# A change to a kernel

A Trainium2 kernel in raw Bass. Each change is traced through the code before it is run; then its result is given, and at the end why.

## The inputs

From the reference program:

~~~python
kernel_name = 'mk_macaron_d1_jaxref_r8_5e8370'
_drawn_inputs = setup_inputs
def setup_inputs(seed: int=0):
    np.random.seed(seed)
    _w = jnp.asarray
    def _L0_attn_setup():
        import jax, jax.numpy as jnp
        import numpy as np
        B, T, D, H = (4, 256, 128, 16)
        E = D // H
        DH = D // 4
        key = jax.random.key(seed)
        ks = jax.random.split(key, 9)
        s = D ** (-0.5)
        return {'x': jax.random.normal(ks[0], (B, T, D), jnp.float32), 'q_w': jax.random.normal(ks[1], (D, D), jnp.float32) * s, 'k_w': jax.random.normal(ks[2], (D, D), jnp.float32) * s, 'v_w': jax.random.normal(ks[3], (D, D), jnp.float32) * s, 'o_w': jax.random.normal(ks[4], (D, D), jnp.float32) * s, 'cs_w1': jax.random.normal(ks[5], (DH, D), jnp.float32) * s, 'cs_b1': jnp.zeros((DH,), jnp.float32), 'cs_w2': jax.random.normal(ks[6], (H, DH), jnp.float32) * DH ** (-0.5), 'cs_b2': jnp.zeros((H,), jnp.float32), 'decay_params': jax.random.normal(ks[7], (H, E), jnp.float32) + 3.0}
    _L0_attn_in = _L0_attn_setup()
    def _L0_ffn_setup():
        import jax, jax.numpy as jnp
        import numpy as np
        def _binarize(w):
            alpha = jax.lax.stop_gradient(jnp.mean(jnp.abs(w), axis=1, keepdims=True))
            bw = alpha * jnp.sign(w)
            return w + jax.lax.stop_gradient(bw - w)
        key = jax.random.key(seed)
        k1, k2, k3, k4, k5 = jax.random.split(key, 5)
        D, H = (128, 512)
        x = jax.random.normal(k1, (64, 196, D), dtype=jnp.float32)
        w1 = jax.random.normal(k2, (H, D), dtype=jnp.float32) * 0.02
        b1 = jax.random.normal(k3, (H,), dtype=jnp.float32) * 0.02
        w2 = jax.random.normal(k4, (D, H), dtype=jnp.float32) * 0.02
        b2 = jax.random.normal(k5, (D,), dtype=jnp.float32) * 0.02
        return {'x': x, 'w1': w1, 'b1': b1, 'w2': w2, 'b2': b2}
    _L0_ffn_in = _L0_ffn_setup()
    _d = {'L0_attn_x': _L0_attn_in['x'], 'L0_attn_q_w': _L0_attn_in['q_w'], 'L0_attn_k_w': _L0_attn_in['k_w'], 'L0_attn_v_w': _L0_attn_in['v_w'], 'L0_attn_o_w': _L0_attn_in['o_w'], 'L0_attn_cs_w1': _L0_attn_in['cs_w1'], 'L0_attn_cs_b1': _L0_attn_in['cs_b1'], 'L0_attn_cs_w2': _L0_attn_in['cs_w2'], 'L0_attn_cs_b2': _L0_attn_in['cs_b2'], 'L0_attn_decay_params': _L0_attn_in['decay_params'], 'L0_ffn_w1': _L0_ffn_in['w1'], 'L0_ffn_b1': _L0_ffn_in['b1'], 'L0_ffn_w2': _L0_ffn_in['w2'], 'L0_ffn_b2': _L0_ffn_in['b2']}
    _x0 = _d['L0_attn_x']
    _d['L0_attn_x'] = jax.random.normal(jax.random.fold_in(jax.random.key(seed), 1), (32, 256, 128), dtype=_x0.dtype)
    del _x0
    return _d
def setup_inputs(seed=0):
    import zlib
    import numpy as np
    out = dict(_drawn_inputs(seed))
    spreads = {'L0_attn_cs_b1': (0.0, 0.419), 'L0_attn_cs_b2': (0.0, 0.1)}
    factors = {'L0_ffn_b1': 8.0, 'L0_ffn_b2': 4.233}
    for name, (base, spread) in spreads.items():
        noise = np.random.default_rng([zlib.crc32(name.encode()), seed]).standard_normal(out[name].shape)
        drawn = base * np.exp(spread * noise) if base else spread * noise
        out[name] = jnp.asarray(drawn.astype(out[name].dtype))
    for name, factor in factors.items():
        out[name] = (out[name] * factor).astype(out[name].dtype)
    return out
~~~

## The kernel

This version passes the check below. Parts that the changes do not touch are left out, as marked.

~~~python
from contextlib import ExitStack
import concourse.bass as bass
from concourse import mybir
F32 = mybir.dt.float32
F32R = mybir.dt.float32r
ALU = mybir.AluOpType
ACT = mybir.ActivationFunctionType
AX_X = mybir.AxisListType.X
P = 128
BANK = 512
EPS = 1e-5
LAM_MAX = 0.9995
def macaron(nc, x, q_w, k_w, v_w, o_w, cs_w1, cs_b1, cs_w2, cs_b2, decay, w1, b1, w2, b2, out):
    SEQS, T, D = x.shape
    HEADS, E = decay.shape
    DH = cs_w1.shape[0]
    HID = w1.shape[0]
    TOKENS = SEQS * T
    BLK = 2 * BANK
    TILES = BLK // P
    NB = TOKENS // BLK
    NJ = HID // P
    assert D == P and HEADS * E == P and BLK % T == 0 and NB % 2 == 0 and NB >= 4 and NJ % 2 == 0 and E % 4 == 0
    LAG = 3
    DOWN_LAG = 3
    NP = 4
    WORK_FFN = (0, NB * (NJ + E))
    WORK_ATTN = NB * NJ
    TURN_ATTN = 2 * NB + 1
    TURN_FFN2 = TURN_ATTN + 5 + 7 * (NB - 1) + 2
    def turn_ffn(phase, n, what):
        if isinstance(n, int) and n == NB - 1 and what == "out":
            return (TURN_ATTN + 1, TURN_FFN2 + 2 * n)[phase]
        return (1, TURN_FFN2)[phase] + 2 * n + {"in": 0, "out": 1}[what]
    TURN_LAST = TURN_FFN2 + 2 * NB - 1
    def turn_first(what):
        return TURN_ATTN + {"q": -1, "k": 0, "v": 2, "c1": 3, "c2": 4}[what]
    def turn_attn(n, what, last=False):
        order = ["in", "out"] if last else ["in", "q", "k", "v", "out", "c1", "c2"]
        return TURN_ATTN + 5 + 7 * n + order.index(what)
    with ExitStack() as ctx:
        def sb(name, shape, dt=F32):
            return ctx.enter_context(nc.sbuf_tensor(name, shape, dt))
        def sem(name):
            return ctx.enter_context(nc.semaphore(name))
        turn = ctx.enter_context(nc.psum_tensor("turn", [P, BLK], F32))
        work = ctx.enter_context(nc.psum_tensor("work", [P, 2, BLK], F32))
        acc = ctx.enter_context(nc.psum_tensor("acc", [P, BLK], F32))
        x_res = sb("x_res", [P, NB * TILES, D])
        xn = sb("xn", [P, 2, TILES, D])
        bn = sb("bn", [P, 2, TILES, 6])
        neg_mean = sb("neg_mean", [P, 2, TILES])
        neg_mean_rstd = sb("neg_mean_rstd", [P, 2, TILES])
        diff = sb("diff", [P, 2, TILES])
        var_eps = sb("var_eps", [P, 2, TILES])
        rstd = sb("rstd", [P, 2, TILES])
# ... lines 57 to 104 left out
        x_load = [sem("x_load_0"), sem("x_load_1")]
# ... lines 106 to 109 left out
        consts = sem("consts")
        prep_dve = sem("prep_dve")
        prep_act = sem("prep_act")
        prep_pe = sem("prep_pe")
        bn_done = sem("bn_done")
        stats_done = sem("stats_done")
        moment_step = sem("moment_step")
        rstd_done = sem("rstd_done")
        shift_done = sem("shift_done")
        xn_done = sem("xn_done")
        turn_filled = sem("turn_filled")
        turn_drained = sem("turn_drained")
        xT_hi_done = sem("xT_hi_done")
        work_filled = sem("work_filled")
        work_drained = sem("work_drained")
        act_hi_done = sem("act_hi_done")
# ... lines 126 to 138 left out
        HALVES = [slice(0, BANK), slice(BANK, BLK)]
        def blocks(eng, body):
            body(0, 0, True, False)
            with eng.Fori(0, (NB - 4) // 2) as i:
                body(i * 2 + 1, 1, False, False)
                body(i * 2 + 2, 0, False, False)
            for n in range(NB - 3, NB):
                body(n, n % 2, False, n == NB - 1)
        block = ctx.enter_context(nc.Block())
        @block.sync
        def _(sp):
            for n in range(NB):
                if n >= 2:
                    sp.wait_ge(x_load[n % 2], 16 * (n // 2))
                sp.dma_start(x_res[:, n * TILES:(n + 1) * TILES, :],
                             x_dram[:, n * TILES:(n + 1) * TILES, :]).then_inc(x_load[n % 2], 16)
            for n in range(NB):
                sp.wait_ge(turn_drained, (turn_ffn(1, n + 1, "out") if n < NB - 1 else TURN_LAST) + 1)
                if n >= 2:
                    sp.wait_ge(x_store[n % 2], 16 * (n // 2))
                sp.dma_start(out_dram[:, n * TILES:(n + 1) * TILES, :],
                             x_res[:, n * TILES:(n + 1) * TILES, :]).then_inc(x_store[n % 2], 16)
            sp.wait_ge(x_store[0], 16 * (NB // 2))
            sp.wait_ge(x_store[1], 16 * (NB // 2))
        @block.gpsimd
        def _(pool):
            nc.gpsimd.memset(minus_half[:], -0.5).then_inc(consts, 1)
            nc.gpsimd.memset(ident[:], 0.0).then_inc(consts, 1)
            pool.wait_ge(consts, 2)
            nc.gpsimd.affine_select(out=ident[:], in_=ident[:], compare_op=ALU.not_equal, fill=1.0, base=0,
                                    pattern=[[-1, P]], channel_multiplier=1).then_inc(consts, 1)
            pool.wait_ge(consts, 3)
            def inverse_std(g, par, for_act=False):
                pool.wait_ge(stats_done, g + 1)
                nc.gpsimd.tensor_tensor(rstd[:, par, :], var_eps[:, par, :], minus_half[:],
                                        ALU.pow).then_inc(rstd_done, 1)
                if for_act:
                    pool.wait_ge(rstd_done, g + 1)
                    nc.gpsimd.tensor_tensor(neg_mean_rstd[:, par, :], neg_mean[:, par, :], rstd[:, par, :],
                                            ALU.mult).then_inc(shift_done, 1)
            inverse_std(0, 0)
            inverse_std(1, 1)
            def ffn(phase):
                def body(n, par, first, last):
                    for j in range(NJ - 1):
                        pool.wait_ge((act_hi_done, dve_hi_done)[j % 2], (phase * NB + n) * (NJ // 2) + j // 2 + 1)
                        nc.gpsimd.tensor_tensor(gelu_lo[:, j, :], gelu[:, j, :], gelu_hi[:, j, :].bitcast(F32),
                                                ALU.subtract).then_inc(pool_lo_done, 1)
                        if j == 1 and not (phase == 1 and isinstance(n, int) and n + 2 >= NB):
                            inverse_std(2 * phase * NB + n + 2, par)
                blocks(pool, body)
            def attn(n, par, first, last):
                for f in range(E):
                    if f == 4:
                        inverse_std(NB + n + 2, par, True)
                    s = n * E + f
                    pool.wait_ge(work_drained, WORK_ATTN + s + 1)
                    if f == 0:
                        pool.wait_ge(turn_drained, (turn_first("q") if first else turn_attn(n - 1, "q")) + 1)
                    if not (first and f < NP):
                        pool.wait_ge(qS_used, s - NP + 1)
                    nc.gpsimd.tensor_tensor(qS[:, f % NP, :], qT[:, par, :], state[:, f % NP, :],
                                            ALU.mult).then_inc(qS_done, 1)
            ffn(0)
            blocks(pool, attn)
            ffn(1)
        @block.scalar
        def _(act):
# ... lines 207 to 215 left out
            for m, (dst, src) in enumerate(loads):
                act.dma_start(dst, src).then_inc(w_ffn_load if m < N_FFN_LOADS else w_attn_load, 16)
            def prep_ffn():
                act.wait_ge(consts, 1)
# ... lines 220 to 233 left out
            def prep_attn():
                act.wait_ge(w_attn_load, 16 * (N_LOADS - N_FFN_LOADS))
                nc.scalar.activation(decay_tanh[:], decay_sb[:], ACT.Tanh, scale=0.5).then_inc(decay_tanh_done, 1)
                nc.scalar.mul(cs_b2_half[:], cs_b2_sb[:], 0.5).then_inc(prep_act, 1)
                act.wait_ge(prep_pe, 2)
                nc.scalar.copy(projT[:].rearrange("p a b -> p (a b)"), acc[:, 0:4 * P]).then_inc(prep_act, 1)
                nc.scalar.copy(v_wT[:].rearrange("p (f h) -> p f h", h=HEADS),
                               acc[:, 2 * P:3 * P].rearrange("p (h f) -> p f h", f=E)).then_inc(prep_act, 1)
                nc.scalar.copy(cs_w1T[:], acc[:, BANK:BANK + DH]).then_inc(prep_act, 1)
                nc.scalar.copy(cs_w2T[:], acc[0:DH, BANK + P:BANK + 2 * P]).then_inc(prep_act, 1)
            def prep_out():
                act.wait_ge(prep_pe, 3)
                nc.scalar.copy(o_wT[:].rearrange("p a b -> p (a b)"), acc[:]).then_inc(prep_act, 1)
                act.wait_ge(prep_dve, PREP_DVE)
            def split_hi(use, par):
                act.wait_ge(turn_filled, use + 1)
                nc.scalar.copy(xT_hi[:, par, :], turn[:]).then_inc(xT_hi_done, 1)
            def keep_xT(use):
                act.wait_ge(turn_filled, use + 1)
                nc.scalar.copy(xT[:], turn[:]).then_inc(turn_drained, 1)
            def result(par, read, count, scale, bias):
                act.wait_ge(read, count)
                if scale is None:
                    nc.scalar.copy(yT[:, par, :], acc[:]).then_inc(yT_done, 1)
                else:
                    nc.scalar.activation(yT[:, par, :], acc[:], ACT.Identity, bias=bias,
                                         scale=scale).then_inc(yT_done, 1)
            def ffn(phase):
                def body(n, par, first, last):
                    for j in range(NJ):
                        s = WORK_FFN[phase] + n * NJ + j
                        act.wait_ge(work_filled, s + 1)
                        if not (phase == 0 and first):
                            act.wait_ge(gelu_used, (phase * NB + n - 1) * NJ + j + 1)
                        nc.scalar.activation(gelu[:, j, :], work[:, j % 2, :], ACT.Gelu,
                                             bias=b1_sb[:, j:j + 1], scale=alpha1[:, j:j + 1]
                                             ).then_inc(work_drained, 1)
                        if phase == 0 and first and j == 0:
                            prep_out()
                        if j == 2 and not first:
                            result(1 - par, gelu_used, (phase * NB + n) * NJ, alpha2_half[:, 0:1], b2_half[:, 0:1])
                        if j % 2 == 0:
                            act.wait_ge(work_drained, s + 1)
                            nc.scalar.copy(gelu_hi[:, j, :], gelu[:, j, :]).then_inc(act_hi_done, 1)
                        if j == 1 and not (phase == 1 and last):
                            use = turn_ffn(phase, n, "in")
                            if last:
                                keep_xT(use)
                            else:
                                split_hi(use, 1 - par)
                        if phase == 0 and last and j >= 2:
                            project(("q", "k")[j - 2], turn_first(("q", "k")[j - 2]), 0, None)
                blocks(act, body)
                if phase == 0:
                    project("v", turn_first("v"), 0, None)
                    project("c1", turn_first("c1"), 0, None)
                result(1, gelu_used, (phase + 1) * NB * NJ, alpha2_half[:, 0:1], b2_half[:, 0:1])
                if phase == 0:
                    project("c2", turn_first("c2"), 0, None)
            def project(what, use, par, n):
                act.wait_ge(turn_filled, use + 1)
                if what == "q":
                    if n is not None and not (isinstance(n, int) and n == 0):
                        act.wait_ge(qS_done, n * E)
                    nc.scalar.copy(qT[:, par, :], turn[:]).then_inc(turn_drained, 1)
                elif what == "k":
                    if n is not None and not (isinstance(n, int) and n == 0):
                        act.wait_ge(kv_done, n * E)
                    nc.scalar.copy(kT[:, par, :], turn[:]).then_inc(turn_drained, 1)
                elif what == "v":
                    for a in (0, 1):
                        ins = nc.scalar.copy(v_parts[0:P // 2, par, a, :], turn[a * P // 2:(a + 1) * P // 2, :])
                    ins.then_inc(v_hi_done, 1)
                elif what == "c1":
                    if n is not None:
                        act.wait_ge(lam_step, 2 * n + 2)
                    nc.scalar.activation(c1, turn[0:DH, :], ACT.Tanh, bias=cs_b1_sb[:, 0:1]
                                         ).then_inc(turn_drained, 1)
                elif what == "c2":
                    nc.scalar.activation(c2[:], turn[:], ACT.Tanh, bias=cs_b2_half[:, 0:1], scale=0.5
                                         ).then_inc(turn_drained, 1)
                    act.wait_ge(turn_drained, use + 1)
                    nc.scalar.activation(c2[:], c2[:], ACT.Identity, bias=lam_base[:, 0:1],
                                         scale=lam_scale[:, 0:1]).then_inc(decay_done, 1)
            def normalise(g, n, par):
                for t in range(TILES):
                    m = n * TILES + t
                    src = x_res[:, m:m + 1, :] if isinstance(m, int) else x_res[:, bass.ds(m, 1), :]
                    ins = nc.scalar.activation(xn[:, par, t, :], src, ACT.Identity,
                                               bias=neg_mean_rstd[:, par, t:t + 1], scale=rstd[:, par, t:t + 1])
                ins.then_inc(xn_done, 1)
            def attn(n, par, first, last):
                for f in range(E):
                    if f == 0:
                        use = turn_attn(n, "in", last)
                        if last:
                            split_hi(use, 1 - par)
                        else:
                            keep_xT(use)
                    if f == 3 and not first:
                        result(1 - par, qS_used, n * E, None, None)
                    if f == 4:
                        act.wait_ge(shift_done, n + 1)
                        act.wait_ge(consts, 3)
                        normalise(NB + n + 2, n + 2 - (NB if isinstance(n, int) and n + 2 >= NB else 0), par)
                    if not last:
                        for at, what in ((1, "q"), (2, "k"), (3, "v"), (5, "c1"), (6, "c2")):
                            if f == at:
                                project(what, turn_attn(n, what), 1 - par, n)
            prep_ffn()
            split_hi(0, 0)
# ... lines 345 to 350 left out
        def _(dve):
            step = [0]
            def prep(ins, wait=True):
                ins.then_inc(prep_dve, 1)
                step[0] += 1
                if wait:
                    dve.wait_ge(prep_dve, step[0])
            def prep_signs():
                dve.wait_ge(w_ffn_load, 16 * N_FFN_LOADS)
                w12 = qS[:, 0, :]
                prep(nc.vector.tensor_scalar(neg12, w12, 0.0, None, ALU.is_lt))
                prep(nc.vector.scalar_tensor_tensor(sign12, w12, 0.0, neg12, ALU.is_gt, ALU.subtract))
            def prep_picks():
                dve.wait_ge(consts, 3)
                for f in range(E):
                    src = ident[:].rearrange("p (h e) -> p h e", e=E)[:, :, f:f + 1].broadcast_to([P, HEADS, E])
                    prep(nc.vector.tensor_copy(pick[:, f, :].rearrange("p (h e) -> p h e", e=E), src), False)
                for g in range(E // 2):
                    hi, lo = (ident[:, o + g * HEADS:o + (g + 1) * HEADS].rearrange("p (h a) -> p h a", a=1)
                              .broadcast_to([P, HEADS, E]) for o in (0, P // 2))
                    prep(nc.vector.tensor_tensor(pick_v[:, g, :].rearrange("p (h e) -> p h e", e=E), hi, lo,
                                                 ALU.add), False)
            def prep_rest():
                prep(nc.vector.tensor_scalar(b2_half[:], b2_sb[:], 0.5, None, ALU.mult), False)
                dve.wait_ge(decay_tanh_done, 1)
                prep(nc.vector.tensor_scalar(decay_tanh[:], decay_tanh[:], 0.5, 0.5, ALU.mult, ALU.add))
                prep(nc.vector.tensor_scalar(lam_scale[:], decay_tanh[:], 0.1, None, ALU.mult), False)
                prep(nc.vector.tensor_scalar(lam_base[:], decay_tanh[:], 1.1, None, ALU.mult), False)
                assert step[0] == PREP_DVE
            def tile_stats(g, n, par, first, count):
                for t in range(first, first + count):
                    ins = nc.vector.bn_stats(bn[:, par, t, :], x_res[:, tile(n, t), :])
                if first + count == TILES:
                    ins.then_inc(bn_done, 1)
            def moments_sum(g, n, par):
                mean_e, mean_o, m2_e, m2_o = (bn[:, par, :, k] for k in (1, 4, 2, 5))
                dve.wait_ge(bn_done, g + 1)
                nc.vector.tensor_tensor(neg_mean[:, par, :], mean_e, mean_o, ALU.add)
                nc.vector.tensor_tensor(diff[:, par, :], mean_e, mean_o, ALU.subtract)
                nc.vector.scalar_tensor_tensor(var_eps[:, par, :], m2_e, EPS * D, m2_o, ALU.add, ALU.add
                                               ).then_inc(moment_step, 1)
            def moments_mean(g, n, par):
                dve.wait_ge(moment_step, 2 * g + 1)
                nc.vector.tensor_scalar(neg_mean[:, par, :], neg_mean[:, par, :], -0.5, None, ALU.mult)
                nc.vector.scalar_tensor_tensor(diff[:, par, :], diff[:, par, :], 0.25, diff[:, par, :],
                                               ALU.mult, ALU.mult).then_inc(moment_step, 1)
            def moments_var(g, n, par):
                dve.wait_ge(moment_step, 2 * g + 2)
                nc.vector.scalar_tensor_tensor(var_eps[:, par, :], var_eps[:, par, :], 1.0 / D, diff[:, par, :],
                                               ALU.mult, ALU.add).then_inc(stats_done, 1)
            def statistics(g, n, par):
                tile_stats(g, n, par, 0, TILES)
                for part in (moments_sum, moments_mean, moments_var):
                    part(g, n, par)
            def normalise(g, n, par):
                dve.wait_ge(rstd_done, g + 1)
                for t in range(TILES):
                    ins = nc.vector.tensor_scalar(xn[:, par, t, :], x_res[:, tile(n, t), :],
                                                  neg_mean[:, par, t:t + 1], rstd[:, par, t:t + 1],
                                                  ALU.add, ALU.mult)
                ins.then_inc(xn_done, 1)
            def tile(n, t):
                return bass.ds(n * TILES + t, 1) if not isinstance(n, int) else slice(n * TILES + t, n * TILES + t + 1)
            def tiles(n):
                return bass.ds(n * TILES, TILES) if not isinstance(n, int) else slice(n * TILES, (n + 1) * TILES)
            def add_result(use, n):
                dve.wait_ge(turn_filled, use + 1)
                nc.vector.tensor_tensor(x_res[:, tiles(n), :], x_res[:, tiles(n), :],
                                        turn[:].rearrange("p (t d) -> p t d", d=D), ALU.add
                                        ).then_inc(turn_drained, 1)
            def split_lo(par, count, hi, lo, hi_done, uses=1):
                dve.wait_ge(hi_done, count)
                nc.vector.tensor_tensor(lo[:, par, :], turn[:], hi[:, par, :].bitcast(F32), ALU.subtract
                                        ).then_inc(turn_drained, uses)
            def split_v_lo(par, count):
                dve.wait_ge(v_hi_done, count)
                for a in (0, 1):
                    ins = nc.vector.tensor_tensor(v_parts[P // 2:P, par, a, :], turn[a * P // 2:(a + 1) * P // 2, :],
                                                  v_parts[0:P // 2, par, a, :].bitcast(F32), ALU.subtract)
                ins.then_inc(turn_drained, 1)
            def gelu_hi_part(phase, n, j):
                dve.wait_ge(work_drained, WORK_FFN[phase] + n * NJ + j + 1)
                nc.vector.tensor_copy(gelu_hi[:, j, :], gelu[:, j, :]).then_inc(dve_hi_done, 1)
            def gelu_lo_part(phase, n):
                j = NJ - 1
                dve.wait_ge(dve_hi_done, (phase * NB + n) * (NJ // 2) + j // 2 + 1)
                nc.vector.tensor_tensor(gelu_lo[:, j, :], gelu[:, j, :], gelu_hi[:, j, :].bitcast(F32), ALU.subtract
                                        ).then_inc(dve_lo_done, 1)
            def next_norm(phase, n, par, part):
                ahead = n + 2
                if isinstance(n, int) and ahead >= NB:
                    ahead -= NB
                    if phase == 2:
                        return
                part(phase * NB + n + 2, ahead, par)
            def ffn(phase):
                def body(n, par, first, last):
                    gelu_hi_part(phase, n, 1)
                    next_norm(2 * phase, n, par, lambda g, m, p: tile_stats(g, m, p, 0, TILES // 2))
                    if not last:
                        split_lo(1 - par, phase * NB + n + 2, xT_hi, xT_lo, xT_hi_done,
                                 2 if phase == 0 and first else 1)
                    next_norm(2 * phase, n, par, lambda g, m, p: tile_stats(g, m, p, TILES // 2, TILES // 2))
                    for part in (moments_sum, moments_mean, moments_var):
                        next_norm(2 * phase, n, par, part)
                    if not (phase == 0 and first):
                        add_result(turn_ffn(phase, n, "out"), NB - 1 if first else n - 1)
                    next_norm(2 * phase, n, par, normalise)
                    gelu_hi_part(phase, n, NJ - 1)
                    gelu_lo_part(phase, n)
                return body
            prep_picks()
            dve.wait_ge(x_load[0], 16)
            statistics(0, 0, 0)
            prep_signs()
            normalise(0, 0, 0)
            dve.wait_ge(x_load[1], 16)
            statistics(1, 1, 1)
            split_lo(0, 1, xT_hi, xT_lo, xT_hi_done)
            normalise(1, 1, 1)
            prep_rest()
            def ffn_first():
                dve.wait_ge(x_load[0], 16 * 2)
                ffn(0)(0, 0, True, False)
                with dve.Fori(0, (NB - 4) // 2) as i:
                    for half in (0, 1):
                        dve.wait_ge(x_load[1 - half], 16 * (i + 2 + half))
                        ffn(0)(i * 2 + 1 + half, 1 - half, False, False)
                for n in range(NB - 3, NB):
                    if n + 2 < NB:
                        dve.wait_ge(x_load[n % 2], 16 * ((n + 2) // 2 + 1))
                    ffn(0)(n, n % 2, False, n == NB - 1)
            def decay_of(par, count, m):
                dve.wait_ge(decay_done, m + 1)
                nc.vector.tensor_scalar(lam[:, par, :], c2[:], LAM_MAX, 0.0, ALU.min, ALU.max
                                        ).then_inc(lam_step, 1)
                dve.wait_ge(lam_step, count + 1)
                nc.vector.memset(lam[:, par, :].rearrange("p (s t) -> p s t", t=T)[:, :, 0:1], 0.0
                                 ).then_inc(lam_step, 1)
            def attn(n, par, first, last):
                for f in range(E):
                    s = WORK_ATTN + n * E + f
                    dve.wait_ge(work_filled, s + 1)
                    nc.vector.tensor_tensor(work[:, f % 2, :], work[:, f % 2, :], kT[:, par, :], ALU.mult
                                            ).then_inc(kv_done, 1)
                    if f < 2:
                        next_norm(1, n, par, lambda g, m, p: tile_stats(g, m, p, f * TILES // 2, TILES // 2))
                    elif f == 2:
                        next_norm(1, n, par, moments_sum)
                        next_norm(1, n, par, moments_mean)
                    elif f == 3:
                        next_norm(1, n, par, moments_var)
                    if f == 0 and not first:
                        decay_of(par, n * 2, n)
                    if not (first and f < NP):
                        dve.wait_ge(qS_done, n * E + f - NP + 1)
                    if f == 0:
                        dve.wait_ge(lam_step, n * 2 + 2)
                    dve.wait_ge(kv_done, n * E + f + 1)
                    nc.vector.tensor_tensor_scan(state[:, f % NP, :], lam[:, par, :], work[:, f % 2, :], 0.0,
                                                 ALU.mult, ALU.add).then_inc(work_drained, 1)
                    if f == 0 and last:
                        split_lo(1 - par, NB + 1, xT_hi, xT_lo, xT_hi_done)
                    if f == 3 and not last:
                        split_v_lo(1 - par, n + 2)
                    if f == 4:
                        add_result(turn_attn(n, "out", last), NB - 1 if first else n - 1)
            ffn_first()
            split_v_lo(0, 1)
            decay_of(0, 0, 0)
            blocks(dve, attn)
            blocks(dve, ffn(1))
            add_result(TURN_LAST, NB - 1)
        @block.tensor
        def _(pe):
            def turn_tiles(dst, src_of, ins_of=None):
                for t in range(TILES):
                    ins = nc.tensor.transpose(dst[:, t * P:(t + 1) * P], src_of(t), ident[:])
                return ins
            def prep_ffn():
                pe.wait_ge(consts, 3)
                pe.wait_ge(prep_dve, SIGNS)
                for j in range(NJ + HID // P):
                    nc.tensor.transpose(work[:, 0, j * P:(j + 1) * P], sign12[:, j * P:(j + 1) * P], ident[:])
                nc.tensor.transpose(work[:, 1, 0:NJ], b1_rows[:], ident[0:NJ, 0:NJ]).then_inc(prep_pe, 1)
            def prep_attn():
                pe.wait_ge(w_attn_load, 16 * (N_LOADS - N_FFN_LOADS))
                for j in range(4):
                    nc.tensor.transpose(acc[:, j * P:(j + 1) * P], proj_sb[:, j, :], ident[:])
                nc.tensor.transpose(acc[:, BANK:BANK + DH], cs_w1_sb[:], ident[0:DH, 0:DH])
                nc.tensor.transpose(acc[0:DH, BANK + P:BANK + 2 * P], cs_w2_sb[:], ident[:]).then_inc(prep_pe, 1)
            def prep_out():
                pe.wait_ge(prep_act, PREP_ACT - 1)
                pe.wait_ge(prep_dve, PICKS)
                for f in range(E):
                    ins = nc.tensor.matmul(acc[:, f * P:(f + 1) * P], pick[:, f, :], projT[:, 3, :],
                                           start=True, stop=True)
                ins.then_inc(prep_pe, 1)
            def turn_in(use, g, par, uses=1):
                pe.wait_ge(xn_done, g + 1)
                if not (isinstance(use, int) and use == 0):
                    pe.wait_ge(turn_drained, use)
                turn_tiles(turn, lambda t: xn[:, par, t, :]).then_inc(turn_filled, uses)
            def turn_out(use, g, par):
                pe.wait_ge(yT_done, g + 1)
                pe.wait_ge(turn_drained, use)
                turn_tiles(turn, lambda t: yT[:, par, t * P:(t + 1) * P]).then_inc(turn_filled, 1)
            def hidden(phase, n, j, par, first):
                s = WORK_FFN[phase] + n * NJ + j
                if not (phase == 0 and first and j < 2):
                    pe.wait_ge(work_drained, s - 1)
                for half in HALVES:
                    w = sign1T[:, j * P:(j + 1) * P]
                    nc.tensor.matmul(work[:, j % 2, half], w, xT_hi[:, par, half], start=True, stop=False)
                    ins = nc.tensor.matmul(work[:, j % 2, half], w, xT_lo[:, par, half], start=False, stop=True)
                ins.then_inc(work_filled, 1)
            def down(phase, n, j, first):
                if j < NJ - 1:
                    pe.wait_ge(pool_lo_done, (phase * NB + n) * (NJ - 1) + j + 1)
                else:
                    pe.wait_ge(dve_lo_done, phase * NB + n + 1)
                if j == 0 and not (phase == 0 and first):
                    pe.wait_ge(yT_done, 2 * phase * NB + n)
                for half in HALVES:
                    w = sign2T[:, j * D:(j + 1) * D]
                    nc.tensor.matmul(acc[:, half], w, gelu_hi[:, j, half], start=(j == 0), stop=False)
                    ins = nc.tensor.matmul(acc[:, half], w, gelu_lo[:, j, half], start=False, stop=(j == NJ - 1))
                ins.then_inc(gelu_used, 1)
            def ffn(phase):
                def body(n, par, first, last):
                    for j in range(NJ):
                        if j == 0:
                            use = (turn_ffn(phase, n - 1, "in") if not first
                                   else 0 if phase == 0 else turn_attn(NB - 1, "in", True))
                            pe.wait_ge(turn_drained, use + 1)
                        hidden(phase, n, j, par, first)
                        if phase == 0 and first and j == 0:
                            prep_out()
                        if phase == 0 and first and j == DOWN_LAG:
                            pe.wait_ge(prep_act, PREP_ACT)
                        if j == 1 and not (phase == 1 and last):
                            turn_in(turn_ffn(phase, n, "in"), 2 * phase * NB + n + 1, 1 - par,
                                    2 if phase == 0 and first else 1)
                        if phase == 0 and last and j >= 2:
                            project(("q", "k")[j - 2], turn_first(("q", "k")[j - 2]))
                        if j >= DOWN_LAG:
                            down(phase, n, j - DOWN_LAG, first)
                        elif not first:
                            down(phase, n - 1, j - DOWN_LAG + NJ, False)
                        if j == NJ - 1 and not (phase == 0 and first):
                            turn_out(turn_ffn(phase, n, "out"), 2 * phase * NB + n - 1, 1 - par)
                blocks(pe, body)
                for m, j in enumerate(range(NJ - DOWN_LAG, NJ)):
                    down(phase, NB - 1, j, False)
                    if phase == 0:
                        project(("v", "c1", "c2")[m], turn_first(("v", "c1", "c2")[m]))
            def project(what, use):
                pe.wait_ge(turn_drained, use)
                w, src, rows = {"q": (projT[:, 0, :], xT, P), "k": (projT[:, 1, :], xT, P),
                                "v": (v_wT[:], xT, P), "c1": (cs_w1T[:], xT, DH),
                                "c2": (cs_w2T[:], c1, P)}[what]
                for half in HALVES:
                    ins = nc.tensor.matmul(turn[0:rows, half], w, src[:, half], start=True, stop=True)
                ins.then_inc(turn_filled, 1)
            def spread_v(n, f, par):
                pe.wait_ge(work_drained, WORK_ATTN + n * E + f - 1)
                for half in HALVES:
                    ins = nc.tensor.matmul(work[:, f % 2, half], pick_v[:, f % (E // 2), :],
                                           v_parts[:, par, f // (E // 2), half], start=True, stop=True)
                ins.then_inc(work_filled, 1)
            def out_proj(n, f):
                pe.wait_ge(qS_done, n * E + f + 1)
                if f == 0:
                    pe.wait_ge(yT_done, NB + n)
                for half in HALVES:
                    ins = nc.tensor.matmul(acc[:, half], o_wT[:, f, :], qS[:, f % NP, half],
                                           start=(f == 0), stop=(f == E - 1))
                ins.then_inc(qS_used, 1)
            def attn(n, par, first, last):
                for f in range(E):
                    if f == 0:
                        pe.wait_ge(turn_drained, (turn_first("v") if first else turn_attn(n - 1, "v")) + 1)
                    spread_v(n, f, par)
                    if f == 0:
                        turn_in(turn_attn(n, "in", last), NB + n + 1, 1 - par)
                    if not last and 1 <= f <= 3:
                        what = ("q", "k", "v")[f - 1]
                        project(what, turn_attn(n, what))
                    if f >= LAG:
                        out_proj(n, f - LAG)
                    elif not first:
                        out_proj(n - 1, f - LAG + E)
                    if f == 4:
                        turn_out(turn_attn(n, "out", last), NB + n - 1, 1 - par)
                    if not last and 5 <= f <= 6:
                        what = ("c1", "c2")[f - 5]
                        project(what, turn_attn(n, what))
            prep_ffn()
            turn_in(0, 0, 0)
            prep_attn()
            pe.wait_ge(prep_act, PREP_FFN)
            ffn(0)
            blocks(pe, attn)
# ... lines 654 to 657 left out
N_LOADS, N_FFN_LOADS = 13, 4
PICKS = 8
SIGNS = PICKS + 4 + 2
PREP_DVE = SIGNS + 4
PREP_FFN = 1 + 4 + 1 + 2 + 3
PREP_ACT = PREP_FFN + 1 + 5
_INS = ["L0_attn_x", "L0_attn_q_w", "L0_attn_k_w", "L0_attn_v_w", "L0_attn_o_w", "L0_attn_cs_w1", "L0_attn_cs_b1",
        "L0_attn_cs_w2", "L0_attn_cs_b2", "L0_attn_decay_params", "L0_ffn_w1", "L0_ffn_b1", "L0_ffn_w2", "L0_ffn_b2"]
def kernel(**inputs):
# ... lines 667 to 672 left out
    for name in _INS:
        a = _np.ascontiguousarray(inputs[name])
        arrays[f"in_{name}"] = a
        args.append(nc.dram_tensor(f"in_{name}", a.shape, _mybir.dt.from_np(a.dtype), kind="ExternalInput").ap())
    shape = arrays["in_L0_attn_x"].shape
    args.append(nc.dram_tensor("out_0", shape, _mybir.dt.float32, kind="ExternalOutput").ap())
# ... lines 679 to 682 left out
~~~

## The check

Each version is built for the chip and then run in the instruction-level simulator with its race detector on. The run must end, and the outputs must be finite and agree with the reference within bounds. A version can fail by a data race, a semaphore race, a deadlock, NaN or inf, wrong values, a read of memory that it has not written, or a refusal by the build. The simulator fills memory that was never written with NaN and refuses most reads of bytes that still belong to an earlier tile.

## Change 1, to the kernel above

~~~diff
--- before.py
+++ after.py
@@ -23,6 +23,7 @@
     assert D == P and HEADS * E == P and BLK % T == 0 and NB % 2 == 0 and NB >= 4 and NJ % 2 == 0 and E % 4 == 0
     LAG = 3
     DOWN_LAG = 3
+    ACT_TILES = 3
     NP = 4
     WORK_FFN = (0, NB * (NJ + E))
     WORK_ATTN = NB * NJ
@@ -116,7 +117,8 @@
         moment_step = sem("moment_step")
         rstd_done = sem("rstd_done")
         shift_done = sem("shift_done")
-        xn_done = sem("xn_done")
+        xn_dve_done = sem("xn_dve_done")
+        xn_act_done = sem("xn_act_done")
         turn_filled = sem("turn_filled")
         turn_drained = sem("turn_drained")
         xT_hi_done = sem("xT_hi_done")
@@ -168,14 +170,13 @@
             nc.gpsimd.affine_select(out=ident[:], in_=ident[:], compare_op=ALU.not_equal, fill=1.0, base=0,
                                     pattern=[[-1, P]], channel_multiplier=1).then_inc(consts, 1)
             pool.wait_ge(consts, 3)
-            def inverse_std(g, par, for_act=False):
+            def inverse_std(g, par):
                 pool.wait_ge(stats_done, g + 1)
                 nc.gpsimd.tensor_tensor(rstd[:, par, :], var_eps[:, par, :], minus_half[:],
                                         ALU.pow).then_inc(rstd_done, 1)
-                if for_act:
-                    pool.wait_ge(rstd_done, g + 1)
-                    nc.gpsimd.tensor_tensor(neg_mean_rstd[:, par, :], neg_mean[:, par, :], rstd[:, par, :],
-                                            ALU.mult).then_inc(shift_done, 1)
+                pool.wait_ge(rstd_done, g + 1)
+                nc.gpsimd.tensor_tensor(neg_mean_rstd[:, par, :], neg_mean[:, par, :], rstd[:, par, :],
+                                        ALU.mult).then_inc(shift_done, 1)
             inverse_std(0, 0)
             inverse_std(1, 1)
             def ffn(phase):
@@ -190,7 +191,7 @@
             def attn(n, par, first, last):
                 for f in range(E):
                     if f == 4:
-                        inverse_std(NB + n + 2, par, True)
+                        inverse_std(NB + n + 2, par)
                     s = n * E + f
                     pool.wait_ge(work_drained, WORK_ATTN + s + 1)
                     if f == 0:
@@ -258,6 +259,20 @@
                 else:
                     nc.scalar.activation(yT[:, par, :], acc[:], ACT.Identity, bias=bias,
                                          scale=scale).then_inc(yT_done, 1)
+            def normalise(phase, n, par, count):
+                ahead = n + 2
+                if isinstance(n, int) and ahead >= NB:
+                    ahead -= NB
+                    if phase == 2:
+                        return
+                act.wait_ge(shift_done, phase * NB + n + 1)
+                act.wait_ge(consts, 3)
+                for t in range(TILES - count, TILES):
+                    m = ahead * TILES + t
+                    src = x_res[:, m:m + 1, :] if isinstance(m, int) else x_res[:, bass.ds(m, 1), :]
+                    ins = nc.scalar.activation(xn[:, par, t, :], src, ACT.Identity,
+                                               bias=neg_mean_rstd[:, par, t:t + 1], scale=rstd[:, par, t:t + 1])
+                ins.then_inc(xn_act_done, 1)
             def ffn(phase):
                 def body(n, par, first, last):
                     for j in range(NJ):
@@ -283,6 +298,8 @@
                                 split_hi(use, 1 - par)
                         if phase == 0 and last and j >= 2:
                             project(("q", "k")[j - 2], turn_first(("q", "k")[j - 2]), 0, None)
+                        if j == NJ - 1:
+                            normalise(2 * phase, n, par, ACT_TILES)
                 blocks(act, body)
                 if phase == 0:
                     project("v", turn_first("v"), 0, None)
@@ -315,13 +332,6 @@
                     act.wait_ge(turn_drained, use + 1)
                     nc.scalar.activation(c2[:], c2[:], ACT.Identity, bias=lam_base[:, 0:1],
                                          scale=lam_scale[:, 0:1]).then_inc(decay_done, 1)
-            def normalise(g, n, par):
-                for t in range(TILES):
-                    m = n * TILES + t
-                    src = x_res[:, m:m + 1, :] if isinstance(m, int) else x_res[:, bass.ds(m, 1), :]
-                    ins = nc.scalar.activation(xn[:, par, t, :], src, ACT.Identity,
-                                               bias=neg_mean_rstd[:, par, t:t + 1], scale=rstd[:, par, t:t + 1])
-                ins.then_inc(xn_done, 1)
             def attn(n, par, first, last):
                 for f in range(E):
                     if f == 0:
@@ -333,9 +343,7 @@
                     if f == 3 and not first:
                         result(1 - par, qS_used, n * E, None, None)
                     if f == 4:
-                        act.wait_ge(shift_done, n + 1)
-                        act.wait_ge(consts, 3)
-                        normalise(NB + n + 2, n + 2 - (NB if isinstance(n, int) and n + 2 >= NB else 0), par)
+                        normalise(1, n, par, TILES)
                     if not last:
                         for at, what in ((1, "q"), (2, "k"), (3, "v"), (5, "c1"), (6, "c2")):
                             if f == at:
@@ -402,13 +410,13 @@
                 tile_stats(g, n, par, 0, TILES)
                 for part in (moments_sum, moments_mean, moments_var):
                     part(g, n, par)
-            def normalise(g, n, par):
+            def normalise(g, n, par, count=TILES - ACT_TILES):
                 dve.wait_ge(rstd_done, g + 1)
-                for t in range(TILES):
+                for t in range(count):
                     ins = nc.vector.tensor_scalar(xn[:, par, t, :], x_res[:, tile(n, t), :],
                                                   neg_mean[:, par, t:t + 1], rstd[:, par, t:t + 1],
                                                   ALU.add, ALU.mult)
-                ins.then_inc(xn_done, 1)
+                ins.then_inc(xn_dve_done, 1)
             def tile(n, t):
                 return bass.ds(n * TILES + t, 1) if not isinstance(n, int) else slice(n * TILES + t, n * TILES + t + 1)
             def tiles(n):
@@ -446,13 +454,10 @@
             def ffn(phase):
                 def body(n, par, first, last):
                     gelu_hi_part(phase, n, 1)
-                    next_norm(2 * phase, n, par, lambda g, m, p: tile_stats(g, m, p, 0, TILES // 2))
+                    next_norm(2 * phase, n, par, statistics)
                     if not last:
                         split_lo(1 - par, phase * NB + n + 2, xT_hi, xT_lo, xT_hi_done,
                                  2 if phase == 0 and first else 1)
-                    next_norm(2 * phase, n, par, lambda g, m, p: tile_stats(g, m, p, TILES // 2, TILES // 2))
-                    for part in (moments_sum, moments_mean, moments_var):
-                        next_norm(2 * phase, n, par, part)
                     if not (phase == 0 and first):
                         add_result(turn_ffn(phase, n, "out"), NB - 1 if first else n - 1)
                     next_norm(2 * phase, n, par, normalise)
@@ -463,11 +468,11 @@
             dve.wait_ge(x_load[0], 16)
             statistics(0, 0, 0)
             prep_signs()
-            normalise(0, 0, 0)
+            normalise(0, 0, 0, TILES)
             dve.wait_ge(x_load[1], 16)
             statistics(1, 1, 1)
             split_lo(0, 1, xT_hi, xT_lo, xT_hi_done)
-            normalise(1, 1, 1)
+            normalise(1, 1, 1, TILES)
             prep_rest()
             def ffn_first():
                 dve.wait_ge(x_load[0], 16 * 2)
@@ -546,8 +551,13 @@
                     ins = nc.tensor.matmul(acc[:, f * P:(f + 1) * P], pick[:, f, :], projT[:, 3, :],
                                            start=True, stop=True)
                 ins.then_inc(prep_pe, 1)
-            def turn_in(use, g, par, uses=1):
-                pe.wait_ge(xn_done, g + 1)
+            def turn_in(use, g, par, uses=1, shared=True, shared_from=0):
+                if isinstance(g, int) and g < 2:
+                    pe.wait_ge(xn_dve_done, g + 1)
+                else:
+                    pe.wait_ge(xn_act_done, g - 1)
+                    if shared:
+                        pe.wait_ge(xn_dve_done, g + 1 - shared_from)
                 if not (isinstance(use, int) and use == 0):
                     pe.wait_ge(turn_drained, use)
                 turn_tiles(turn, lambda t: xn[:, par, t, :]).then_inc(turn_filled, uses)
@@ -590,7 +600,8 @@
                             pe.wait_ge(prep_act, PREP_ACT)
                         if j == 1 and not (phase == 1 and last):
                             turn_in(turn_ffn(phase, n, "in"), 2 * phase * NB + n + 1, 1 - par,
-                                    2 if phase == 0 and first else 1)
+                                    2 if phase == 0 and first else 1,
+                                    shared=not (phase == 1 and first), shared_from=phase * NB)
                         if phase == 0 and last and j >= 2:
                             project(("q", "k")[j - 2], turn_first(("q", "k")[j - 2]))
                         if j >= DOWN_LAG:
@@ -632,7 +643,7 @@
                         pe.wait_ge(turn_drained, (turn_first("v") if first else turn_attn(n - 1, "v")) + 1)
                     spread_v(n, f, par)
                     if f == 0:
-                        turn_in(turn_attn(n, "in", last), NB + n + 1, 1 - par)
+                        turn_in(turn_attn(n, "in", last), NB + n + 1, 1 - par, shared=first)
                     if not last and 1 <= f <= 3:
                         what = ("q", "k", "v")[f - 1]
                         project(what, turn_attn(n, what))
~~~

### Trace

1. Hunks in order.
- `ACT_TILES = 3` is a new constant.
- `xn_done` splits into `xn_dve_done` and `xn_act_done`.
- Pool: `inverse_std` loses `for_act`, so each group writes `rstd` and `neg_mean_rstd` and raises `shift_done`. The attn call drops its flag.
- ACT: a new `normalise(phase, n, par, count)` reads `x_res`, `rstd` and `neg_mean_rstd`, and writes `xn` tiles `TILES - count` to 7. It is called in ffn at `j == NJ - 1` and in attn at `f == 4`. The old one and its `shift_done` wait are removed.
- DVE: `normalise` covers the first `count` tiles. In the ffn body `statistics` runs whole, before `split_lo`. The prologue normalises all 8 tiles.
- PE: `turn_in` waits on the two new semaphores, with `shared` and `shared_from`.

2. Sizes: x is 32 x 256 x 128, so TOKENS = 8192, BLK = 1024, TILES = 8, NB = 8. HID is 512, so NJ = 4. HEADS = 16 and E = 8. Groups g are 0-7 for ffn phase 0, 8-15 for attn, 16-23 for the second ffn.

3. Does the DVE count `xn_dve_done` match `turn_in`? The prologue gives 2, and ffn(0) adds 8, for 10. ffn(0) n=0 calls `turn_in` with g=1, which waits for 2. At n=1, g=2 waits for 3, raised by body 0. At n=7, g=8 waits for 9, raised by body 6. Attn n=0 has g=9 and waits for 10, raised by body 7. In ffn(1) n=1, g=18 and `shared_from` is 8, so it waits for 11; body 0 of ffn(1) takes 10 to 11. At n=6, g=23 waits for 16, raised by body 5. Every count agrees.

4. Does the ACT count match? Group g=2 should be the first increment, and `pe.wait_ge(xn_act_done, g - 1)` asks for 1. Attn n=0 asks g=9 for 8, the eighth ffn(0) call. Attn n=7 asks g=16 for 15: 8 from ffn(0) plus attn n=0 to 6. ffn(1) n=0 asks g=17 for 16, which is attn n=7. These also agree, and `shared` is false just where ACT writes all 8 tiles.

5. Do the tile ranges of the two writers meet? DVE writes t = 0-4 in ffn, ACT t = 5-7, so they are disjoint. In attn ACT takes `TILES - 8 = 0` to 7, and DVE does not normalise there. The operands are SBUF with per-partition fp32 columns, the same forms as in the removed ACT code. `m` is an int or a loop expression, and both are handled. Nothing here is illegal for the engine.

6. What does `shift_done` count now? Pool calls `inverse_std(0, 0)` and `inverse_std(1, 1)`, and both now end in `.then_inc(shift_done, 1)`. Then ffn(0) body n adds group n+2, attn adds `NB + n + 2`, and ffn(1) adds `2 * NB + n + 2`. So group g being finished means `shift_done` is g+1.

7. What does ACT wait for? The new line is `act.wait_ge(shift_done, phase * NB + n + 1)`, and the group being normalised is `phase * NB + n + 2`. Finished means `phase * NB + n + 3`. The wait is two short. Before the change `shift_done` rose only in the attn bodies, starting with g=10 at attn n=0, so n+1 was exact there. The two prologue increments now stand in that count.

8. First trip, ffn(0) n=0, par=0, group 2. The wait is for 1, which `inverse_std(0, 0)` meets. ACT then reads `rstd[:, 0, 5:8]`, `neg_mean_rstd[:, 0, 5:8]` and tiles 21-23 of `x_res` (ahead = 2). Pool writes the same columns in `inverse_std(2, 0)`, at its j=1 turn, after `stats_done` 3.

9. Does another path order ACT's read after Pool's write? Before it, ACT at j=3 waits `work_filled` 4. PE issues `hidden` j=3 after `work_drained` 2, and after `turn_in` of g=1, which waits `xn_dve_done` 2 from the DVE prologue. `down` j=0, the first to wait on Pool through `pool_lo_done`, comes after `hidden` j=3 on PE. ACT's `gelu_used` waits are skipped by `not (phase == 0 and first)`. At j=1 `split_hi` waits `turn_filled`, raised by that same `turn_in`. `act_hi_done` flows from ACT, not to it. `consts` 3 is a startup value. No wait leads from `inverse_std(2, 0)` to this ACT read.

10. The `x_res` read has the same gap. Block 2 arrives on `x_load[0]` at 32. Only DVE waits for that, in `dve.wait_ge(x_load[0], 16 * 2)`, and ACT would have inherited it through `stats_done` and a true `shift_done` 3. With the short wait, the DMA write of tiles 16-23 and ACT's read of tiles 21-23 are unordered as well. The Trainium skill states that engines run in parallel and synchronise only through semaphores. If the DMA were late, ACT could read bytes not yet written.

11. Middle trip, attn n=3, g=13: the wait is 12, while Pool's finish of g=13 is 14. Value 12 means group 11, two turns earlier with the same parity, hence stale statistics. ACT at f=4 has waited at f=3 on `qS_used` 24 in `result`; that needs Pool's products of the previous block, not its `inverse_std` at f=4 of this one. Last trips: ffn(1) n=5, g=23, waits 22 against 24; n=6 and 7 return, as Pool skips them.

12. Is there a second gap on `neg_mean`? Pool now reads `neg_mean[:, 0, :]` of group 0 after `rstd_done` 1, and DVE's `moments_sum` of group 2 rewrites it. DVE waits `rstd_done` 1 and 2 in the prologue. The second comes from an instruction that follows that product on Pool's queue, but the semaphore belongs to the later `pow`, not to the product. This is a weaker suspicion; step 9 does not need it.

13. Does moving `statistics` ahead of `split_lo` block a queue? `statistics` waits only on DVE's own `bn_done` and `moment_step`, so no cycle arises. ACT at j=3 waits for values Pool raised earlier, so it does not block either. No deadlock is seen.

14. Parts of `kernel` and `prep_ffn` are left out; nothing above rests on them. Ranking: the short `shift_done` wait holds for every group on every schedule, and leaves ACT's reads of `rstd`, `neg_mean_rstd` and, in the first ffn, freshly loaded `x_res` unordered against Pool and the DMA. With the race detector on, that should be reported before stale statistics could show as wrong values. The forecast is a data race in ffn(0), at the first block.

Verdict before the run: it fails with a data race (chance of passing: 3 in 100).

### Result

The version failed with a data race.

~~~text
RaceCondition: Single-core race (core 0)
READ(x_res) without proper synchronization with prior op WRITE(x_res) that updates x_load_0 to 32, but this READ only waited on x_load_0 >= 16. The prior op is SDMA packets on HWDGE queue of SP (qSPDynamicHW) engines 0,1,2,3,4,5,6,7,8,9,10,11,12,13,14,15 (#2 on engine 0).
Prior Instruction I-55 :  SP DMACopy wait:S[x_load_0]>=16 out=[dt.float32@x_res_set+2048:[[8192, 128], [128, 8], [1, 128]]] in=[dt.float32@in_L0_attn_x_set+262144:[[128, 128], [16384, 8], [1, 128]]] queue=qSPDynamicHW mode=Copy oob_is_err=True cce_op=AluOpType.bypass single_packet=False ant_dge_precooked=True  update:S[x_load_0]+=16
Current Instruction I-595 : ACT Activation wait:S[consts]>=3 out=[dt.float32@xn_set+640:[[2048, 128], [1, 128]]] in=[dt.float32@x_res_set+2688:[[8192, 128], [1, 128]], dt.float32@neg_mean_rstd_set+5:[[16, 128], [1, 1]], dt.float32@rstd_set+5:[[16, 128], [1, 1]], 0] func=ActivationFunctionType.Identity 
~~~

## Trying a fix

Steps 7, 8 and 10 found this fault. I-595 is ACT's normalise of group 2, tile 21 (x_res column 2688, rstd column 5); I-55 is SP's load of block 2, raising x_load_0 to 32. The wait must demand shift_done for group phase * NB + n + 2.

~~~diff
--- before.py
+++ after.py
@@ -266,5 +266,5 @@
                     if phase == 2:
                         return
-                act.wait_ge(shift_done, phase * NB + n + 1)
+                act.wait_ge(shift_done, phase * NB + n + 3)
                 act.wait_ge(consts, 3)
                 for t in range(TILES - count, TILES):
~~~

At n = 0 the wait is 3, so DVE's x_load_0 wait of 32, its statistics and both Pool products precede ACT's read. The last wait, 24, equals Pool's total. Pool reaches each product without ACT's j = 3 normalise, so no cycle shows. For neg_mean, later bodies inherit ACT's wait; group 0's product precedes the pow that raises rstd_done to 2 on Pool's queue. The risk is the detector's view of that, or a fault hidden so far. Chance of passing: 88 in 100.

The patched version passed the check.

The run confirms that `shift_done` at `n + 3` orders ACT's reads after Pool and, through DVE's statistics and load wait, after the DMA; it was not run on a chip. The patch cures the fault and adds no more order than needed: 3 to 24 are exactly the values Pool reaches for groups 2 to 23. All of the change stays, and no other printed wait has the slip. The pass reports no race on `neg_mean`, but no run tested that point alone.

## Why change 1 failed

A count wait covers only the increments up to its number, so its number must reach the increment of the group that is read, unless another path orders that read. The Trainium skill's overview says that engines run in parallel and synchronise only through semaphores. Before the change, DVE normalised these tiles itself, behind its own load wait, and attention's bodies alone raised `shift_done`. A chip could read old bytes of `x_res` or old statistics, depending on timing.

The trace in hindsight. The forecast of the trace was right. Steps 6 to 8 decided it, by counting `shift_done` as g + 1 against a wait two short; step 10 named the very pair reported.

Step 10 is false in "Only DVE waits for that": SP also waits for 32 on `x_load[0]`, at n = 4, before it issues block 4. That orders nothing for ACT.

Step 14 is false in "holds for every group": groups 0 and 1 are normalised wholly by DVE, so the short wait concerns groups 2 to 23.

Step 12's doubt about `neg_mean` did not show in the patched version, which adds no DVE wait for it. For group 0 the order rests on Pool's queue, where the product comes before the `pow` that raises `rstd_done` to 2; later groups also have ACT's wait. The short wait for attention and the second ffn, step 11, was not reported by the failing run, and the same edited line mends it.

To carry over. When a semaphore that only some groups raised is made to rise for every group, recount each wait on it from the first increment, prologue included. Then check that the engine newly reading the data inherits every write it depends on, a DMA load included, through that wait or another.
